# A change to a kernel

A Trainium2 kernel in Tile. Each change is traced through the code before it is run; then its result is given, and at the end why.

## The inputs

From the reference program:

~~~python
kernel_name = 'mk_adj_resnorm_d4_adj_256_214e18'
~~~

The reference program's inputs, by name, type and shape:

~~~text
x: float32 [4096, 256]
adj: int32 [4096, 4096]
L0_gnn_W: float32 [256, 256]
L0_gnn_a_src: float32 [4, 64]
L0_gnn_a_dst: float32 [4, 64]
L1_gnn_W: float32 [4, 256, 64]
L1_gnn_a: float32 [4, 128, 1]
L2_gnn_W1: float32 [256, 256]
L2_gnn_b1: float32 [256]
L2_gnn_W2: float32 [256, 256]
L2_gnn_b2: float32 [256]
L2_gnn_W3: float32 [256, 256]
L2_gnn_b3: float32 [256]
L2_gnn_a: float32 [2, 256]
L3_gnn_W: float32 [256, 256]
L3_gnn_a: float32 [512, 1]
L3_gnn_fc_W: float32 [512, 256]
~~~

## The kernel

This version passes the check below. Parts that the changes do not touch are left out, as marked.

~~~python
from contextlib import ExitStack
import concourse.bass as bass
import concourse.tile as tile
from concourse import mybir
from concourse.masks import make_identity
from concourse._compat import with_exitstack
F32 = mybir.dt.float32
F16 = mybir.dt.float16
BF16 = mybir.dt.bfloat16
FP8 = mybir.dt.float8e4
I32 = mybir.dt.int32
I8 = mybir.dt.int8
# ... lines 13 to 18 left out
P = 128
N = 4096
F = 256
NT = N // P
KT = F // P
BT = 4
W = BT * P
NB = NT // BT
JG = 8
NEG_SLOPE = 0.2
SLOPE = 1.0 - NEG_SLOPE
EPS = 1e-5
BANK = 512
SHIFT = 40.0
ONE = 56.0
H4, D4 = 4, 64
C4 = D4 + 1
VW = 2 * C4 * 3
# ... lines 37 to 40 left out
LEAD = 6
MIX = 17
# ... lines 43 to 46 left out
HEADS = (4, 4, 2, 2)
WIDTH = (65, 65, 129, 257)
VALS = tuple(h * w for h, w in zip(HEADS, WIDTH))
LOGS = (3, 3, 2, 1)
EXPS = (1, 1, 0, 0)
TERMS = tuple(a + b for a, b in zip(LOGS, EXPS))
ROW = tuple(v + 2 * t for v, t in zip(VALS, TERMS))
KEXP = 10.0
WHOLE = (0, 0, 3, 1)
# ... lines 56 to 83 left out
def kernel_body(ctx: ExitStack, tc: tile.TileContext, ins: dict, out: bass.AP):
    nc = tc.nc
    const = ctx.enter_context(tc.tile_pool(name="const", bufs=1))
    dram = ctx.enter_context(tc.tile_pool(name="xs", bufs=1, space=DRAM))
    ident = const.tile([P, P], F32, name="ident")
    make_identity(nc, ident)
    shared = {
# ... lines 91 to 93 left out
        "shift1": const.tile([P, 1], F32, name="shift1"),
        "shift2": const.tile([P, 1], F32, name="shift2"),
        "shift3": const.tile([4, 4], F32, name="shift3"),
        "zero": const.tile([4, 4], F32, name="zero"),
# ... lines 98 to 119 left out
class Program:
    def __init__(self, tc, ctx, ins, out, shared):
        self.tc, self.nc, self.ins, self.out, self.shared = tc, tc.nc, ins, out, shared
        self.ctx = ctx
        self.wpool = self.pool("w", 2)
        self.small = self.pool("small", 1)
        self.io = self.pool("pio", 2)
        self.g0 = self.pool("g0", 16)
        self.wp = self.pool("wp", 10)
        self.ld = self.pool("ld", 4)
        self.ep = self.pool("ep", 2)
        self.ptwo = [self.pool(f"ptwo{k}", 2, space=PSUM) for k in range(2)]
        self.pfour = self.pool("pfour", 4, space=PSUM)
        self.banks = self.pfour
    def pool(self, name, bufs, **kw):
        return self.ctx.enter_context(self.tc.tile_pool(name=name, bufs=bufs, **kw))
    @staticmethod
    def bank(pool):
        return pool.tile([P, BANK], F32, name="bank")
    def weights(self, n):
        nc, ins, H = self.nc, self.ins, HEADS[n]
        V = F if n < 3 else 2 * F
        wext = self.wpool.tile([P, KT, 2 * F + 4 * H4], F32, name="wext")
        ablks, nats, brow = [], [], None
        if n < 2:
            nc.sync.dma_start(out=wext[:, :, :F], in_=to_tiles(ins[f"W{n}T"]))
            for k, a in enumerate(("src", "dst")):
                ablk = self.small.tile([P, KT, H4], F32, name=f"ablk{k}")
                nc.vector.memset(ablk, 0.0)
                for h in range(H4):
                    r = slice((h % 2) * D4, (h % 2) * D4 + D4)
                    vec = ins["a0s" if k == 0 else "a0d"][h] if n == 0 else ins["a1"][h, k * D4:(k + 1) * D4]
                    load_vec(nc, ablk[r, h // 2, h:h + 1], vec)
                ablks.append(ablk)
                nats.append(ins[f"W{n}"])
        elif n == 2:
            nc.sync.dma_start(out=wext[:, :, :F], in_=to_tiles(ins["W23T"]))
            for k in range(2):
                ablk = self.small.tile([P, KT, 2], F32, name=f"ablk{k}")
                nc.vector.memset(ablk, 0.0)
                for h in range(2):
                    load_vec(nc, ablk[:, h, h:h + 1], ins["a2"][h, k * P:(k + 1) * P])
                ablks.append(ablk)
                nats.append(ins["W21" if k == 0 else "W22"])
            brow = self.small.tile([1, F + 3 * H], F32, name="brow")
            nc.sync.dma_start(out=brow[:, :F], in_=ins["b23"].rearrange("(o f) -> o f", o=1))
            ones = self.small.tile([1, P], F32, name="ones")
            nc.vector.memset(ones, 1.0)
            self.ones = ones
        else:
            fc = to_tiles(ins["fc3"])
            for k in range(2):
                nc.sync.dma_start(out=wext[:, :, k * F:(k + 1) * F], in_=fc[:, k * KT:(k + 1) * KT, :])
                ablk = self.small.tile([P, KT, 1], F32, name=f"ablk{k}")
                for q in range(KT):
                    load_vec(nc, ablk[:, q, 0:1], ins["a3"][(k * KT + q) * P:(k * KT + q + 1) * P])
                ablks.append(ablk)
                nats.append(ins["W3T"])
        T = TERMS[n]
        def scaled(dst, src, k):
            nc.vector.tensor_scalar(dst[:, k * T:(k + 1) * T], src, SLOPE, None, op0=ALU.mult)
            if k == 1:
                nc.vector.tensor_scalar(dst[:, 2 * T:3 * T], src, NEG_SLOPE, None, op0=ALU.mult)
                if n == 3:
                    nc.vector.tensor_scalar(dst[:, 3 * T:4 * T], src, -NEG_SLOPE, None, op0=ALU.mult)
        for k in range(2):
            nat = self.io.tile([P, KT, F], F32, name="nat")
            nc.sync.dma_start(out=nat, in_=to_tiles(nats[k]))
            for m in range(KT):
                pw = self.bank(self.banks)
                for q in range(KT):
                    nc.tensor.matmul(pw[:, :T], nat[:, q, m * P:(m + 1) * P], ablks[k][:, q, :],
                                     start=(q == 0), stop=(q == KT - 1))
                scaled(wext[:, m, V:], pw[:, :T], k)
            if n == 2:
                bcol = self.small.tile([P, KT], F32, name=f"bcol{k}")
                for q in range(KT):
                    load_vec(nc, bcol[:, q:q + 1], ins["b21" if k == 0 else "b22"][q * P:(q + 1) * P])
                pb = self.bank(self.banks)
                for q in range(KT):
                    nc.tensor.matmul(pb[:1, :T], bcol[:, q:q + 1], ablks[k][:, q, :],
# ... lines 201 to 249 stand in the diff
            return ctx.enter_context(tc.tile_pool(name=name, bufs=bufs))
        cst, rawp, mkp, ohp = pool("icst", 1), pool("raw", 4), pool("imk", 2), pool("oh", 8)
        wk, cmp_ = pool("iwk", 2), pool("cm", 3)
        iotaI = wk.tile([P, WMAX], I32, name="iotaI", bufs=1)
        nc.gpsimd.iota(iotaI, pattern=[[1, WMAX]], base=1, channel_multiplier=0)
        iota = cst.tile([P, WMAX], F16, name="iota")
        nc.vector.tensor_copy(iota, iotaI)
        node = cst.tile([P, NT], I32, name="node")
        nc.gpsimd.iota(node, pattern=[[P, NT]], base=0, channel_multiplier=1)
        dig = cst.tile([P, NT, 4], FP8, name="dig")
        nc.vector.memset(dig, 0.0)
        for k, sh in enumerate((8, 4, 0)):
            d = cst.tile([P, NT], I32, name=f"d{k}")
            nc.vector.tensor_scalar(d, node, sh, 15, op0=ALU.logical_shift_right, op1=ALU.bitwise_and)
            nc.vector.tensor_copy(dig[:, :, k], d, saturate=False)
        digw = dig.rearrange("p j c -> p (j c)").bitcast(I32)
        ones = cst.tile([P, P], BF16, name="ones")
        nc.vector.memset(ones, 1.0)
        tri = cst.tile([P, P], BF16, name="tri")
        nc.gpsimd.affine_select(out=tri, in_=ones, pattern=[[1, P]], compare_op=ALU.is_gt, fill=0.0,
                                base=0, channel_multiplier=-1)
        bt = cst.tile([P, BT, NT], BF16, name="bt")
        tot = cst.tile([P, BT], BF16, name="tot")
        nc.gpsimd.affine_select(out=tot, in_=ones[:, :BT], pattern=[[-NT, BT]], compare_op=ALU.is_ge, fill=0.0,
                                base=0, channel_multiplier=1)
        nc.gpsimd.affine_select(out=tot, in_=tot, pattern=[[NT, BT]], compare_op=ALU.is_ge, fill=0.0,
                                base=NT - 1, channel_multiplier=-1)
        full = tot.rearrange("p (t o) -> p t o", o=1)
        nc.vector.tensor_copy(bt, full.to_broadcast([P, BT, NT]))
        nc.gpsimd.affine_select(out=bt[:, :, :MIX], in_=bt[:, :, :MIX], pattern=[[NT, BT], [1, MIX]],
                                compare_op=ALU.is_gt, fill=0.0, base=0, channel_multiplier=-1)
        nc.vector.tensor_scalar(bt[:, :, MIX:], bt[:, :, MIX:], -1.0, None, op0=ALU.mult)
        nc.gpsimd.affine_select(out=bt[:, :, MIX:], in_=bt[:, :, MIX:], pattern=[[-NT, BT], [-1, NT - MIX]],
                                compare_op=ALU.is_ge, fill=0.0, base=-MIX, channel_multiplier=1)
# ... lines 284 to 287 left out
        for j in range(NT):
            m = 0
            while m < NT:
# ... lines 291 to 294 left out
                while e < NT and e != j and WINDOW[e, j] == WINDOW[m, j]:
                    e += 1
                a, n = WINDOW[m, j]
                nc.gpsimd.memset(lo[:, m:e, j], a * P - 1.0 - (CAP if j >= MIX else 0))
                nc.gpsimd.memset(wid[:, m:e, j], float(n * P))
                m = e
        total = cst.tile([P, NT], F32, name="total")
        bad = cst.tile([P, BT, NT], F32, name="bad")
        nc.vector.memset(bad, 0.0)
        class Block:
            def __init__(self, blk):
                self.blk = blk
                self.mk = mkp.tile([P, NT, BT, MC], U8, name="mk")
                self.red = wk.tile([P, BT, NT], F32, name="red")
            def prepare(self, part):
# ... lines 310 to 312 left out
                q0, q1 = part * JG, (part + 1) * JG
                for q in range(q0, q1, 2):
                    raw = rawp.tile([P, 2, W], I32, name="raw")
                    nc.sync.dma_start(out=raw, in_=ins["adjB"][blk, :, q:q + 2, :])
                    src = raw.rearrange("p j (t i) -> p j t i", t=BT)
                    nc.scalar.activation(mk[:, q:q + 2, :, :P], src, AF.Copy, scale=EDGE)
                nc.vector.tensor_copy(mkw[:, q0:q1, :, P // 4:],
                                      digw[:, q0:q1].rearrange("p (j t o) -> p j t o", t=1, o=1)
                                      .to_broadcast([P, JG, BT, 1]))
                nc.vector.tensor_reduce(self.red[:, :, q0:q1].rearrange("p t j -> p j t"),
                                        mkw[:, q0:q1, :, :P // 4], AX.X, ALU.max)
                if part == BT - 1:
                    self.places()
            def places(self):
                blk = self.blk
                if blk >= NB - max(WHOLE):
                    nc.sync.dma_start(out=shared["maskW"][blk], in_=self.mk)
# ... lines 330 to 333 left out
                pt = prog.bank(prog.pfour)
                nc.tensor.matmul(pt[:, :P], flat, ones, start=True, stop=True)
                totals = wk.tile([P, P], BF16, name="totals")
                nc.scalar.copy(totals, pt[:, :P])
                pq = prog.bank(prog.pfour)
# ... lines 339 to 347 left out
                nc.vector.tensor_tensor(here, here, hit, op=ALU.mult)
                nc.vector.tensor_copy(total[:, ms], pq[:, P:P + BT])
                for col in (wid[:, ms, :], None):
                    off = wk.tile([P, BT, NT], F32, name="off")
                    if col is None:
# ... lines 353 to 357 left out
            def pack(self, it):
                m, mk = self.blk * BT + it, self.mk
                cm = cmp_.tile([P, NP, P], U8, name="cm")
                nc.scalar.copy(cm[:, FRONT, :], mk[:, m, it, :P])
                order = [j for j in range(NT) if j != m]
                touches = {}
                for j in order:
                    a, n = WINDOW[m, j]
                    for k in range(a, a + n):
                        touches.setdefault(k // 3, []).append((j, k))
                accs = {}
                for j in order:
# ... lines 370 to 373 left out
                    for k in range(a, a + n):
                        b, s = divmod(k, 3)
                        if b not in accs:
                            accs[b] = prog.bank(prog.pfour)
                        nc.tensor.matmul(accs[b][:, s * MC:(s + 1) * MC], oh[:, (k - a) * P:(k - a + 1) * P],
                                         mk[:, j, it, :].bitcast(FP8), start=touches[b][0] == (j, k),
                                         stop=touches[b][-1] == (j, k), skip_group_check=True)
                        if touches[b][-1] == (j, k):
                            e = min(3, NG - 3 * b)
                            got = accs[b][:, :e * MC].rearrange("p (s c) -> p s c", c=MC)
                            o = 3 * b + (3 * b >= FRONT)
                            nc.scalar.activation(cm[:, o:o + e, :], got[:, :, :P], AF.Copy, scale=EDGE / 2.0)
                            nc.scalar.copy(self.num[:, it, 3 * b:3 * b + e, :], got[:, :, P:])
                nc.sync.dma_start(out=shared["maskC"][m], in_=cm)
                num = self.num[:, it]
                t = wk.tile([P, NG], F32, name="t")
                nc.vector.scalar_tensor_tensor(t, num[:, :, 0], 16.0, num[:, :, 1], op0=ALU.mult, op1=ALU.add)
                nc.vector.scalar_tensor_tensor(t, t, 16.0, num[:, :, 2], op0=ALU.mult, op1=ALU.add)
                nc.vector.tensor_scalar(shared["idx"][:, m, :FRONT], t[:, :FRONT], float(MIX * P - 1), None, op0=ALU.min)
                nc.vector.tensor_scalar(shared["idx"][:, m, FRONT:], t[:, FRONT:], float(N - 1), None, op0=ALU.min)
        prog = self
        block = Block(0)
        for part in range(BT):
            block.prepare(part)
            yield
        for blk in range(NB):
            following = Block(blk + 1) if blk + 1 < NB else None
            for it in range(BT):
                block.pack(it)
                if following is not None:
                    following.prepare(it)
                yield
            block = following
        col = wk.tile([P, 2], F32, name="col", bufs=1)
        nc.vector.tensor_reduce(col[:, 0:1], bad.rearrange("p m j -> p (m j)"), AX.X, ALU.max)
        nc.vector.tensor_scalar(total, total, float(CAP), None, op0=ALU.is_gt)
        nc.vector.tensor_reduce(col[:, 1:2], total, AX.X, ALU.max)
        nc.vector.tensor_tensor(col[:, 0:1], col[:, 0:1], col[:, 1:2], op=ALU.max)
        pf = self.bank(self.pfour)
        nc.tensor.transpose(pf[:1, :P], col[:, 0:1], shared["ident"])
        worst = wk.tile([1, 1], F32, name="worst", bufs=1)
        nc.vector.tensor_reduce(worst, pf[:1, :P], AX.X, ALU.max)
        nc.vector.tensor_copy(shared["flag"], worst)
    def run(self):
        ins, nc = self.ins, self.nc
        w0 = self.weights(0)
# ... lines 420 to 434 stand in the diff
                    next(lists)
                layer.part(m, 1)
            for _ in lists:
                pass
        self.g1 = self.pool("g1", 14)
        self.bk, self.vp, self.dp = self.pool("bk", 1), self.pool("vp", 6), self.pool("dp", 6)
        self.mwp = self.pool("mwp", 2)
        for n in (1, 2, 3):
            following = Layer(self, n)
            layer.close(following)
# ... lines 445 to 450 stand in the diff
        self.slots = {}
        self.accs = None
    def place(self, pos):
        L, n = self.layer, self.layer.n
        per = 1 if n == 3 else 2
        s = pos // per
        if s not in self.slots:
            pool = L.prog.g1 if n == 3 and pos >= HALF else L.prog.g0
            self.slots[s] = pool.tile([P, 2 * ROW[0]], F32, name="G")
        c = (pos % per) * ROW[n]
        return self.slots[s][:, c:c + ROW[n]]
    def load(self, half):
        L, m, n = self.layer, self.m, self.layer.n
        prog, nc, sh = L.prog, L.nc, L.shared
        if half == 0:
            self.S = prog.ld.tile([P, H4, P], F32, name="S")
            nc.sync.dma_start(out=self.S[:, :TERMS[n]], in_=sh["e"][n][m].partition_broadcast(P))
            self.mk = prog.ld.tile([P, NP, P], U8, name="mk")
            nc.sync.dma_start(out=self.mk, in_=sh["maskC"][m])
        else:
            self.y = L.load_x(m)
        for pos in range(HALF * half, HALF * (half + 1)):
            if pos == FRONT:
                nc.sync.dma_start(out=self.place(pos), in_=sh["v"][n][m * P:(m + 1) * P, :])
                continue
            t = pos - (pos > FRONT)
            nc.gpsimd.indirect_dma_start(
                out=self.place(pos), out_offset=None, in_=sh["v"][n][:NODES[t], :],
                in_offset=bass.IndirectOffsetOnAxis(ap=sh["idx"][:, m, t:t + 1], axis=0))
    def half(self, half):
        L, n, nc = self.layer, self.layer.n, self.layer.nc
        prog, sh, S = L.prog, L.shared, self.S
        H, Wd, V, T, A = HEADS[n], WIDTH[n], VALS[n], TERMS[n], LOGS[n]
        if self.accs is None:
            pool = prog.ptwo[1 if n == 3 and self.m % 2 else 0]
            self.accs = [prog.bank(pool) for _ in range(2 if n == 3 else 1)]
        accs = self.accs
        G = [self.place(half * HALF + k) for k in range(HALF)]
        mh = self.mk[:, half * HALF:(half + 1) * HALF, :]
        w = [prog.wp.tile([P, HALF, P], F32, name="w") for _ in range(H)]
        def d(k, h):
            return G[k][:, V + T + h:V + T + h + 1]
        if n == 3:
            for k in range(HALF):
                nc.scalar.activation(w[0][:, k, :], S[:, 0, :], AF.Relu, bias=d(k, 0))
            nc.scalar.activation(w[1], w[0], AF.Exp, scale=-1.0)
            nc.vector.tensor_tensor(w[1], w[1], mh, op=ALU.mult)
            nc.scalar.activation(w[0], w[0], AF.Exp, bias=sh["shift2"])
            nc.vector.tensor_tensor(w[0], w[0], mh, op=ALU.mult)
            heads = (1, 0)
        else:
            for h in range(A, T):
                for k in range(HALF):
                    nc.vector.tensor_scalar(w[h][:, k, :], S[:, h, :], d(k, h), LEAST, op0=ALU.mult, op1=ALU.max)
                nc.vector.tensor_tensor(w[h], w[h], mh, op=ALU.mult)
            for h in range(A):
                for k in range(HALF):
                    nc.scalar.activation(w[h][:, k, :], S[:, h, :], AF.Exp, bias=d(k, h))
                nc.vector.scalar_tensor_tensor(w[h], w[h], LEAST, mh, op0=ALU.max, op1=ALU.mult)
            heads = list(range(A, H)) + list(range(A))
        for h in heads:
            for k in range(HALF):
                pos = half * HALF + k
                how = dict(start=pos == 0 and (n == 3 or h == heads[0]), stop=pos == NP - 1, skip_group_check=True)
                v = G[k][:, h * Wd:(h + 1) * Wd]
                if n < 2:
                    nc.tensor.matmul(accs[0][:Wd, h * P:(h + 1) * P], v, w[h][:, k, :], **how)
# ... lines 518 to 532 stand in the diff
        self.layer.finish(self.m, self.accs[-1], self.y, z)
class Layer:
    def __init__(self, prog, n):
        self.prog, self.n, self.nc, self.shared = prog, n, prog.nc, prog.shared
        self.count = NT - WHOLE[n] * BT
        self.tiles = {}
        self.loaded = set()
# ... lines 540 to 546 stand in the diff
        return self.tiles[m]
    def load(self, m, half):
# ... lines 549 to 561 stand in the diff
            next(self.units, None)
# ... lines 563 to 601 stand in the diff
            following.tile(1).half(0)
            following.load(3, 0)
    def whole_rows(self):
        n, nc, prog, sh = self.n, self.nc, self.prog, self.shared
        H, Wd, T = HEADS[n], WIDTH[n], TERMS[n]
        groups = [range(H)] if n < 3 else [(0,), (1,)]
        for blk in range(NB - WHOLE[n], NB):
            tiles = range(blk * BT, (blk + 1) * BT)
            S = prog.bk.tile([P, T, BT, P], F32, name="Sw")
            for it, m in enumerate(tiles):
                nc.sync.dma_start(out=S[:, :, it, :], in_=sh["e"][n][m].partition_broadcast(P))
            zs = [None] * BT
            for heads in groups:
                accs = [prog.bank(prog.pfour) for _ in range(BT)]
                c0, c1 = heads[0] * Wd, (heads[-1] + 1) * Wd
                vs, mws = {}, {}
                def fetch(j):
                    if j >= NT:
                        return
                    if j % JG == 0:
                        mws[j] = prog.mwp.tile([P, JG, BT, MC], U8, name="mw")
                        nc.sync.dma_start(out=mws[j], in_=sh["maskW"][blk, :, j:j + JG])
                    vs[j] = prog.vp.tile([P, c1 - c0], F32, name="vw")
                    nc.sync.dma_start(out=vs[j], in_=sh["v"][n][j * P:(j + 1) * P, c0:c1])
                for j in range(4):
                    fetch(j)
                for j in range(NT):
                    fetch(j + 4)
                    mj = mws[j - j % JG][:, j % JG, :, :P]
                    v = vs.pop(j)
                    for h in heads:
                        p = prog.dp.tile([P, BT, P], F32, name="pw")
                        d = sh["d"][n][:, j, h if n < 3 else 0:h + 1 if n < 3 else 1]
                        if n < 3:
                            nc.scalar.activation(p, S[:, h], AF.Exp, bias=d)
                            nc.vector.scalar_tensor_tensor(p, p, LEAST, mj, op0=ALU.max, op1=ALU.mult)
                        else:
                            nc.scalar.activation(p, S[:, 0], AF.Relu, bias=d)
                            if h == 0:
                                nc.scalar.activation(p, p, AF.Exp, bias=sh["shift2"])
                            else:
                                nc.scalar.activation(p, p, AF.Exp, scale=-1.0)
                            nc.vector.tensor_tensor(p, p, mj, op=ALU.mult)
                        c = h * Wd - c0
                        for it in range(BT):
                            nc.tensor.matmul(accs[it][:, c:c + Wd], p[:, it, :], v[:, c:c + Wd],
                                             start=(j == 0 and h == heads[0]), stop=(j == NT - 1),
                                             skip_group_check=True)
                    yield
                if n == 3 and heads[0] == 0:
                    for it in range(BT):
                        zs[it] = self.positive(accs[it], whole=True)
# ... lines 654 to 662 stand in the diff
        self.nc.sync.dma_start(out=y, in_=src[m * P:(m + 1) * P, :])
        return y
    def norm(self, y):
        nc, ep = self.nc, self.prog.ep
        st = ep.tile([P, 6], F32, name="st")
        nc.vector.bn_stats(st, y)
        mv = ep.tile([P, 2], F32, name="mv")
        nc.vector.bn_aggr(mv, st)
        v = ep.tile([P, 1], F32, name="v")
        nc.vector.tensor_scalar(v, mv[:, 1:2], EPS, None, op0=ALU.add)
        b = ep.tile([P, 1], I32, name="b")
        nc.vector.tensor_scalar(b, v.bitcast(I32), 1, None, op0=ALU.logical_shift_right)
        nc.vector.tensor_scalar(b, b, -1.0, float(0x5F3759DF), op0=ALU.mult, op1=ALU.add)
        r = b.bitcast(F32)
        u = ep.tile([P, 1], F32, name="u")
        for _ in range(3):
            nc.vector.scalar_tensor_tensor(u, r, v, r, op0=ALU.mult, op1=ALU.mult)
            nc.vector.tensor_scalar(u, u, -0.5, 1.5, op0=ALU.mult, op1=ALU.add)
            nc.vector.tensor_tensor(r, r, u, op=ALU.mult)
        nc.vector.tensor_scalar(y, y, mv[:, 0:1], r, op0=ALU.subtract, op1=ALU.mult)
    def positive(self, acc, whole=False):
        nc, D, Wd = self.nc, WIDTH[3] - 1, WIDTH[3]
        rec = self.prog.ep.tile([P, 1], F32, name="recp")
        nc.vector.reciprocal(rec, acc[:, D:Wd])
        pool = self.prog.bk if whole else self.prog.ep
        z = pool.tile([P, F], F32, name="zw", bufs=BT) if whole else pool.tile([P, F], F32, name="z")
        nc.scalar.activation(z, acc[:, :D], AF.Copy, scale=rec)
        return z
    def finish(self, m, acc, y, z):
        n, nc, ep = self.n, self.nc, self.prog.ep
        H, Wd, V = HEADS[n], WIDTH[n], VALS[n]
        D = Wd - 1
        rec = ep.tile([P, H4], F32, name="rec")
        if n < 3:
            z = ep.tile([P, F], F32, name="z")
            a = acc[:, :V].rearrange("p (h c) -> p h c", h=H)
            r = rec[:, :H].rearrange("p (h o) -> p h o", o=1)
            nc.vector.reciprocal(r, a[:, :, D:])
            nc.vector.tensor_tensor(z.rearrange("p (h c) -> p h c", h=H), a[:, :, :D],
                                    r.to_broadcast([P, H, D]), op=ALU.mult)
            nc.vector.tensor_tensor(y, y, z, op=ALU.add)
        else:
            nc.vector.reciprocal(rec[:, 0:1], acc[:, D:Wd])
            nc.vector.tensor_scalar(rec[:, 0:1], rec[:, 0:1], -1.0, None, op0=ALU.mult)
            nc.vector.scalar_tensor_tensor(z, acc[:, :D], rec[:, 0:1], z, op0=ALU.mult, op1=ALU.add)
            e = ep.tile([P, F], F32, name="e")
            nc.vector.tensor_scalar(e, z, 0.0, None, op0=ALU.min)
            nc.scalar.activation(e, e, AF.Exp)
            nc.vector.scalar_tensor_tensor(y, z, 0.0, y, op0=ALU.max, op1=ALU.add)
            nc.vector.scalar_tensor_tensor(y, e, -1.0, y, op0=ALU.add, op1=ALU.add)
        self.norm(y)
        dst = self.prog.out if n == 3 else self.shared["x"][n + 1]
        nc.sync.dma_start(out=dst[m * P:(m + 1) * P, :], in_=y)
@with_exitstack
def dense_layers(ctx: ExitStack, tc: tile.TileContext, ins: dict, out: bass.AP, ident):
    nc = tc.nc
    const = ctx.enter_context(tc.tile_pool(name="dconst", bufs=1))
    wpool = ctx.enter_context(tc.tile_pool(name="w", bufs=2))
    once = ctx.enter_context(tc.tile_pool(name="once", bufs=1))
    srows = ctx.enter_context(tc.tile_pool(name="srows", bufs=5))
    small = ctx.enter_context(tc.tile_pool(name="small", bufs=1))
    node = ctx.enter_context(tc.tile_pool(name="node", bufs=2))
    vpool = ctx.enter_context(tc.tile_pool(name="v", bufs=1))
    mkpool = ctx.enter_context(tc.tile_pool(name="mk", bufs=6))
    work = ctx.enter_context(tc.tile_pool(name="work", bufs=3))
    mpool = ctx.enter_context(tc.tile_pool(name="m", bufs=3))
    xio = ctx.enter_context(tc.tile_pool(name="xio", bufs=2))
    dram = ctx.enter_context(tc.tile_pool(name="dxs", bufs=1, space=DRAM))
    pacc = ctx.enter_context(tc.tile_pool(name="pacc", bufs=6, space=PSUM))
    pmisc = ctx.enter_context(tc.tile_pool(name="pmisc", bufs=2, space=PSUM))
    ones = const.tile([1, P], F32, name="ones")
    nc.vector.memset(ones, 1.0)
# ... lines 735 to 739 left out
    vD = [None, dram.tile([H4, P, NT, VW], BF16, name="v1"),
# ... lines 741 to 755 left out
    def weights_heads4(wT, nat, src, dst):
        wext = wpool.tile([P, KT, F + 8], F32, name="wext")
# ... lines 758 to 771 left out
    def weights2():
        H = 2
        wext = wpool.tile([P, KT, F + 8], F32, name="wext")
        nc.sync.dma_start(out=wext[:, :, :F], in_=to_tiles(ins["W23T"]))
        brow = small.tile([1, F + 2 * H], F32, name="brow")
# ... lines 777 to 792 left out
    def weights3():
        wext = once.tile([P, KT, 2 * F + 2], F32, name="wext3")
# ... lines 795 to 803 left out
    class Nodes:
        def __init__(self, n, weights):
            self.n = n
            self.H = (4, 4, 2, 1)[n]
            self.wext, self.brow = weights
            H = self.H
            self.d = node.tile([P, NT, 4], F32, name="d")
            self.e = node.tile([P, NT, 4], F32, name="e")
            self.g = node.tile([P, NT, 4], F32, name="g")
            if n == 0:
                self.home()
        def home(self):
# ... lines 816 to 824 left out
            last = NT - BT
# ... lines 826 to 831 left out
        def project(self, x, blk):
            n, H = self.n, self.H
            stay = n == 0 or blk == NB - 1
            sblk = xio.tile([P, 4, BT], F32, name="sblk")
            for it in range(BT):
                j = blk * BT + it
                pt = psum_misc()
                for k in range(KT):
                    nc.tensor.transpose(pt[:, k * P:(k + 1) * P], x[:, it, k * P:(k + 1) * P], ident)
                xT = xio.tile([P, KT, P], F32, name="xT")
                nc.scalar.copy(xT, pt[:, :F].rearrange("p (k i) -> p k i", k=KT))
                def product(c0, c1):
                    pp = psum_misc()
                    for k in range(KT):
                        nc.tensor.matmul(pp[:, :c1 - c0], xT[:, k, :], self.wext[:, k, c0:c1],
                                         start=(k == 0), stop=(k == KT - 1 and self.brow is None))
                    if self.brow is not None:
                        nc.tensor.matmul(pp[:, :c1 - c0], ones, self.brow, start=False, stop=True)
                    return pp
                if n < 2:
                    pp = product(0, F + 2 * H)
                    self.terms(pp[:, F:F + H], pp[:, F + H:F + 2 * H], sblk, j, it)
                    self.split(pp, j, stay)
                elif n == 2:
                    pp = product(0, F + 2 * H)
                    self.terms(pp[:, F:F + H], pp[:, F + H:F + 2 * H], sblk, j, it)
                    t, jt = divmod(j, 16)
                    dst = self.v[t][:, jt, :] if stay else xio.tile([P, 258], F32, name="st")
# ... lines 860 to 864 left out
                else:
                    t, jt = divmod(j, 16)
                    for sign in range(2):
                        pp = product(0 if sign == 0 else 2 + F, 2 + F if sign == 0 else 2 + 2 * F)
                        c0 = 2 if sign == 0 else 0
# ... lines 870 to 872 left out
                        dst = self.v[tt][:, jt, :] if stay else xio.tile([P, F + 1], F32, name="st")
# ... lines 874 to 877 left out
            tiles = slice(blk * BT, (blk + 1) * BT)
            if n < 2:
                nc.scalar.activation(self.g[:, tiles, :], sblk.rearrange("p h t -> p t h"), AF.Exp, scale=-SLOPE)
            elif n == 2:
                nc.scalar.activation(self.e[:, tiles, :H], self.d[:, tiles, :H], AF.Exp, scale=NEG_SLOPE,
                                     bias=self.cshift(NEG_SLOPE))
            else:
                nc.scalar.activation(self.e[:, tiles, 0], self.d[:, tiles, 0], AF.Exp, scale=NEG_SLOPE,
                                     bias=self.cshift(NEG_SLOPE))
                nc.scalar.activation(self.e[:, tiles, 1], self.d[:, tiles, 1], AF.Exp, scale=NEG_SLOPE,
                                     bias=self.cshift(-NEG_SLOPE))
# ... lines 889 to 901 left out
        def terms(self, s, d, sblk, j, it):
            n, H = self.n, self.H
# ... lines 904 to 912 left out
        def split(self, pp, j, stay):
            V = xio.tile([P, H4, 2, C4], F32, name="V")
# ... lines 915 to 928 left out
            else:
                st = xio.tile([P, H4, VW], BF16, name="st")
                nc.scalar.copy(st.rearrange("p h (c a) -> p h a c", a=3), parts)
                nc.sync.dma_start(out=vD[self.n][:, :, j, :].rearrange("h p c -> p h c"), in_=st)
    def masks(n, blk):
        tiles = []
# ... lines 935 to 962 left out
    def norm(y):
        mv = xio.tile([P, BT, 2], F32, name="mv")
        for it in range(BT):
            st = xio.tile([P, 6], F32, name="bst")
# ... lines 967 to 974 left out
    def attend_bits(nodes, blk, h, mk, sb, y):
        accs = [pacc.tile([P, BANK], F32, name="acc") for _ in range(BT)]
# ... lines 977 to 1012 left out
    def attend_weights(nodes, blk, v, mk, sb):
# ... lines 1014 to 1016 left out
        accs = [pacc.tile([P, BANK], F32, name="acc") for _ in range(-(-BT // per))]
# ... lines 1018 to 1033 left out
        for b, acc in enumerate(accs):
# ... lines 1035 to 1038 left out
    def layer(nodes, following):
        n = nodes.n
        nxt = following() if following is not None else None
# ... lines 1042 to 1087 left out
def kernel(**inputs):
# ... lines 1089 to 1116 left out
    arrays, ins = {}, {}
    for name, v in laid.items():
        v = _np.ascontiguousarray(v)
        arrays[f"in_{name}_dram"] = v
        ins[name] = nc.dram_tensor(f"in_{name}_dram", v.shape, _mybir.dt.from_np(v.dtype),
# ... lines 1122 to 1127 left out
~~~

## The check

Each version is built for the chip and then run in the instruction-level simulator with its race detector on. The run must end, and the outputs must be finite and agree with the reference within bounds. A version can fail by a data race, a semaphore race, a deadlock, NaN or inf, wrong values, a read of memory that it has not written, or a refusal by the build. The simulator fills memory that was never written with NaN and refuses most reads of bytes that still belong to an earlier tile. Tile gives a tile its slot at its first write; tiles of one tag take their slots in the order in which the code first writes them, while other ready work may be reordered; a deadlock over slots is found when the kernel is built.

## Change 1, to the kernel above

~~~diff
--- before.py
+++ after.py
@@ -201,49 +201,6 @@
                                      start=(q == 0), stop=(q == KT - 1))
                 scaled(brow[:, V:], pb[:1, :T], k)
         return wext, brow
-    def project(self, n, weights, x, m):
-        nc, H, D = self.nc, HEADS[n], WIDTH[n] - 1
-        wext, brow = weights
-        V = F if n < 3 else 2 * F
-        pt = self.bank(self.banks)
-        for k in range(KT):
-            nc.tensor.transpose(pt[:, k * P:(k + 1) * P], x[:, k * P:(k + 1) * P], self.shared["ident"])
-        xT = self.io.tile([P, KT, P], F32, name="xT")
-        nc.scalar.copy(xT, pt[:, :F].rearrange("p (k i) -> p k i", k=KT))
-        def product(c0, c1):
-            pp = self.bank(self.banks)
-            for k in range(KT):
-                nc.tensor.matmul(pp[:, :c1 - c0], xT[:, k, :], wext[:, k, c0:c1],
-                                 start=(k == 0), stop=(k == KT - 1 and brow is None))
-            if brow is not None:
-                nc.tensor.matmul(pp[:, :c1 - c0], self.ones, brow, start=False, stop=True)
-            return pp
-        T, A = TERMS[n], LOGS[n]
-        row = self.io.tile([P, ROW[n]], F32, name="row")
-        vals = row[:, :VALS[n]].rearrange("p (h c) -> p h c", h=H)
-        terms = row[:, VALS[n]:].rearrange("p (k t) -> p k t", k=2)
-        if n < 3:
-            prods = [(product(0, V + 2 * T + H), 0, H)]
-        else:
-            prods = [(product(0, F), 0, 1), (product(F, 2 * F + 2 * T + H), 1, 2)]
-        sc = prods[-1][0][:, F:]
-        nc.scalar.activation(vals[:, :, D:], sc[:, 2 * T:2 * T + H].rearrange("p (h o) -> p h o", o=1), AF.Exp)
-        st = sc[:, :2 * T].rearrange("p (k t) -> p k t", k=2)
-        nc.vector.tensor_copy(terms[:, :, :A], st[:, :, :A])
-        if WHOLE[n]:
-            nc.vector.tensor_copy(self.shared["d"][n][:, m, :], st[:, 1, :])
-        if EXPS[n]:
-            nc.scalar.activation(terms[:, :, A:], st[:, :, A:], AF.Exp, bias=self.shared["shift1"])
-        for pp, h0, h1 in prods:
-            nc.vector.tensor_tensor(vals[:, h0:h1, :D], pp[:, :F].rearrange("p (h c) -> p h c", h=h1 - h0),
-                                    vals[:, h0:h1, D:].to_broadcast([P, h1 - h0, D]), op=ALU.mult)
-        nc.sync.dma_start(out=self.shared["v"][n][m * P:(m + 1) * P, :], in_=row)
-        pe = self.bank(self.banks)
-        nc.tensor.transpose(pe[:T, :P], terms[:, 0, :], self.shared["ident"])
-        erow = self.io.tile([4, P], F32, name="erow")
-        shift = self.shared["shift3"] if n < 3 else self.shared["zero"]
-        nc.scalar.activation(erow[:T, :], pe[:T, :P], AF.Identity, bias=shift[:T, A:A + 1])
-        nc.sync.dma_start(out=self.shared["e"][n][m], in_=erow[:T, :])
     def lists(self, ctx):
         tc, nc, ins, shared = self.tc, self.nc, self.ins, self.shared
         def pool(name, bufs):
@@ -420,15 +377,18 @@
         layer = Layer(self, 0)
         with ExitStack() as ctx:
             lists = self.lists(ctx)
-            xin = ctx.enter_context(self.tc.tile_pool(name="xin", bufs=3))
-            for m in range(NT):
-                if m < BT:
+            xin = ctx.enter_context(self.tc.tile_pool(name="xin", bufs=4))
+            line = []
+            for m in range(NT + 5):
+                if m < BT or (m % BT == 0 and m < (LEAD + 1) * BT):
                     next(lists)
-                elif m % BT == 0 and m < (LEAD + 1) * BT:
-                    next(lists)
-                x = xin.tile([P, F], F32, name="x")
-                nc.sync.dma_start(out=x, in_=ins["x"][m * P:(m + 1) * P, :])
-                self.project(0, w0, x, m)
+                if m < NT:
+                    x = xin.tile([P, F], F32, name="x")
+                    nc.sync.dma_start(out=x, in_=ins["x"][m * P:(m + 1) * P, :])
+                    line.append(Projection(self, 0, w0, x, m, (self.ptwo[0], self.ptwo[1], self.pfour)))
+                for k, step in enumerate(Projection.STEPS):
+                    if 0 <= m - k < NT:
+                        step(line[m - k])
             for m in range(NT):
                 layer.part(m, 0)
                 if m + LEAD < NT:
@@ -445,6 +405,65 @@
             following.steps()
             layer = following
         layer.close(None)
+class Projection:
+    def __init__(self, prog, n, weights, x, m, banks=None):
+        self.prog, self.n, self.weights, self.x, self.m = prog, n, weights, x, m
+        self.nc, self.shared = prog.nc, prog.shared
+        self.banks = banks or (prog.banks,) * 3
+    def transpose(self):
+        self.pt = self.prog.bank(self.banks[0])
+        for k in range(KT):
+            self.nc.tensor.transpose(self.pt[:, k * P:(k + 1) * P], self.x[:, k * P:(k + 1) * P],
+                                     self.shared["ident"])
+    def copy(self):
+        self.xT = self.prog.io.tile([P, KT, P], F32, name="xT")
+        self.nc.scalar.copy(self.xT, self.pt[:, :F].rearrange("p (k i) -> p k i", k=KT))
+    def multiply(self):
+        nc, n, H, T = self.nc, self.n, HEADS[self.n], TERMS[self.n]
+        wext, brow = self.weights
+        def product(c0, c1):
+            pp = self.prog.bank(self.banks[1])
+            for k in range(KT):
+                nc.tensor.matmul(pp[:, :c1 - c0], self.xT[:, k, :], wext[:, k, c0:c1],
+                                 start=(k == 0), stop=(k == KT - 1 and brow is None))
+            if brow is not None:
+                nc.tensor.matmul(pp[:, :c1 - c0], self.prog.ones, brow, start=False, stop=True)
+            return pp
+        if n < 3:
+            self.prods = [(product(0, F + 2 * T + H), 0, H)]
+        else:
+            self.prods = [(product(0, F), 0, 1), (product(F, 2 * F + 2 * T + H), 1, 2)]
+    def row(self):
+        nc, n, sh = self.nc, self.n, self.shared
+        H, D, T, A, m = HEADS[n], WIDTH[n] - 1, TERMS[n], LOGS[n], self.m
+        row = self.prog.io.tile([P, ROW[n]], F32, name="row")
+        vals = row[:, :VALS[n]].rearrange("p (h c) -> p h c", h=H)
+        self.terms = row[:, VALS[n]:].rearrange("p (k t) -> p k t", k=2)
+        sc = self.prods[-1][0][:, F:]
+        nc.scalar.activation(vals[:, :, D:], sc[:, 2 * T:2 * T + H].rearrange("p (h o) -> p h o", o=1), AF.Exp)
+        st = sc[:, :2 * T].rearrange("p (k t) -> p k t", k=2)
+        nc.vector.tensor_copy(self.terms[:, :, :A], st[:, :, :A])
+        if WHOLE[n]:
+            nc.vector.tensor_copy(sh["d"][n][:, m, :], st[:, 1, :])
+        if EXPS[n]:
+            nc.scalar.activation(self.terms[:, :, A:], st[:, :, A:], AF.Exp, bias=sh["shift1"])
+        for pp, h0, h1 in self.prods:
+            nc.vector.tensor_tensor(vals[:, h0:h1, :D], pp[:, :F].rearrange("p (h c) -> p h c", h=h1 - h0),
+                                    vals[:, h0:h1, D:].to_broadcast([P, h1 - h0, D]), op=ALU.mult)
+        nc.sync.dma_start(out=sh["v"][n][m * P:(m + 1) * P, :], in_=row)
+    def edge(self):
+        self.pe = self.prog.bank(self.banks[2])
+        self.nc.tensor.transpose(self.pe[:TERMS[self.n], :P], self.terms[:, 0, :], self.shared["ident"])
+    def store(self):
+        n, nc, T = self.n, self.nc, TERMS[self.n]
+        erow = self.prog.io.tile([4, P], F32, name="erow")
+        shift = self.shared["shift3"] if n < 3 else self.shared["zero"]
+        nc.scalar.activation(erow[:T, :], self.pe[:T, :P], AF.Identity, bias=shift[:T, LOGS[n]:LOGS[n] + 1])
+        nc.sync.dma_start(out=self.shared["e"][n][self.m], in_=erow[:T, :])
+    STEPS = (transpose, copy, multiply, row, edge, store)
+    def all(self):
+        for step in self.STEPS:
+            step(self)
 class RowTile:
     def __init__(self, layer, m):
         self.layer, self.m = layer, m
@@ -518,15 +537,18 @@
                 else:
                     a = accs[h][:, :Wd] if n == 3 else accs[0][:, h * Wd:(h + 1) * Wd]
                     nc.tensor.matmul(a, w[h][:, k, :], v, **how)
+    def copy(self):
+        L = self.layer
+        if L.n < 2:
+            self.aT = L.prog.ep.tile([C4, H4, P], F32, name="aT")
+            L.nc.scalar.copy(self.aT, self.accs[0][:C4, :].rearrange("p (h i) -> p h i", h=H4))
     def back(self):
-        L, nc = self.layer, self.layer.nc
+        L = self.layer
         if L.n >= 2:
             return
-        aT = L.prog.ep.tile([C4, H4, P], F32, name="aT")
-        nc.scalar.copy(aT, self.accs[0][:C4, :].rearrange("p (h i) -> p h i", h=H4))
         acc = L.prog.bank(L.prog.ptwo[1])
         for h in range(H4):
-            nc.tensor.transpose(acc[:, h * C4:(h + 1) * C4], aT[:, h, :], L.shared["ident"][:C4, :C4])
+            L.nc.tensor.transpose(acc[:, h * C4:(h + 1) * C4], self.aT[:, h, :], L.shared["ident"][:C4, :C4])
         self.accs = [acc]
     def finish(self):
         z = self.layer.positive(self.accs[0]) if self.layer.n == 3 else None
@@ -540,7 +562,9 @@
         self.units = self.whole_rows()
         self.total = WHOLE[n] * NT * (1 if n < 3 else 2)
         self.used = 0
-        self.nxt = None
+        self.nxt = self.proj = self.stored = None
+        self.ready = []
+        self.step = 0
     def tile(self, m):
         if m not in self.tiles:
             self.tiles[m] = RowTile(self, m)
@@ -549,13 +573,15 @@
         if m < self.count and (m, half) not in self.loaded:
             self.loaded.add((m, half))
             self.tile(m).load(half)
-    def project(self, m):
-        if self.n < 3 and m >= 0:
-            t = self.tiles.pop(m)
-            self.prog.banks = self.prog.ptwo[1] if self.n in (0, 2) else self.prog.pfour
-            self.prog.project(self.n + 1, self.nxt, t.y, m)
+    def set_banks(self):
+        self.prog.banks = self.prog.ptwo[1] if self.n in (0, 2) else self.prog.pfour
+    def projection(self, m):
+        if self.n == 3 or m < 0:
+            return None
+        self.set_banks()
+        return Projection(self.prog, self.n + 1, self.nxt, self.tiles.pop(m).y, m)
     def whole(self, step):
-        while self.used < self.total and self.used < self.total * (step + 1) / (2 * self.count - 4):
+        while self.used < self.total and self.used < self.total * (step + 1) / (2 * self.count - 6):
             next(self.units)
             self.used += 1
         if self.used == self.total:
@@ -563,39 +589,98 @@
     def part(self, m, part):
         if part == 0:
             if m == 2 and self.n < 3:
-                self.prog.banks = self.prog.ptwo[1] if self.n in (0, 2) else self.prog.pfour
+                self.set_banks()
                 self.nxt = self.prog.weights(self.n + 1)
             for q in (m, m + 1):
                 for half in range(2):
                     self.load(q, half)
+        if WHOLE[self.n]:
+            self.half_with_whole(m, part)
+        elif part == 0:
+            self.proj = self.projection(m - 2)
+            if self.proj is not None:
+                self.proj.transpose()
             if self.tile(m).accs is None:
                 self.tile(m).half(0)
-            self.project(m - 2)
+            if self.stored is not None:
+                self.stored.store()
+                self.stored = None
+            if self.proj is not None:
+                self.proj.copy()
+            if m >= 1:
+                self.tile(m - 1).copy()
+            if self.proj is not None:
+                self.proj.multiply()
             if m >= 1:
                 self.tile(m - 1).back()
         else:
             self.tile(m).half(1)
+            if self.proj is not None:
+                self.proj.row()
             if m >= 1:
                 self.tile(m - 1).finish()
+            if self.proj is not None:
+                self.proj.edge()
+                self.stored = self.proj
+    def half_with_whole(self, m, part):
+        proj = None
+        self.step = 2 * m + part
+        if self.ready and self.ready[0][0] < self.step:
+            _, y, row = self.ready.pop(0)
+            self.set_banks()
+            proj = Projection(self.prog, self.n + 1, self.nxt, y, row)
+            proj.transpose()
+        if part == 1 or self.tile(m).accs is None:
+            self.tile(m).half(part)
+        if self.stored is not None:
+            self.stored.store()
+            self.stored = None
+        if proj is not None:
+            proj.copy()
+            proj.multiply()
+        if part == 1 and m >= 1:
+            self.tile(m - 1).finish()
+            self.ended(self.tile(m - 1).y, m - 1)
         self.whole(2 * m + part)
+        if proj is not None:
+            proj.row()
+            proj.edge()
+            self.stored = proj
+    def ended(self, y, m):
+        if self.n < 3:
+            self.ready.append((self.step + 1, y, m))
     def steps(self):
         for m in range(self.count):
             for part in range(2):
                 self.part(m, part)
     def close(self, following):
         last = self.count - 1
-        self.project(last - 1)
+        if self.stored is not None:
+            self.stored.store()
         if following is not None:
             following.load(0, 0)
-            if self.n < 2:
+        if WHOLE[self.n]:
+            for _ in self.units:
+                pass
+            self.tile(last).finish()
+            self.ended(self.tile(last).y, last)
+            if following is not None:
                 following.tile(0).half(0)
-        self.tile(last).back()
-        self.tile(last).finish()
-        if self.n == 2:
+            for _, y, m in self.ready:
+                Projection(self.prog, self.n + 1, self.nxt, y, m).all()
+        else:
+            proj = self.projection(last - 1)
+            proj.transpose()
             following.tile(0).half(0)
-        for _ in self.units:
-            pass
-        self.project(last)
+            proj.copy()
+            self.tile(last).copy()
+            proj.multiply()
+            self.tile(last).back()
+            proj.row()
+            self.tile(last).finish()
+            proj.edge()
+            proj.store()
+            self.projection(last).all()
         if following is not None:
             for m in (1, 2):
                 following.load(m, 0)
@@ -654,9 +739,7 @@
             for it, m in enumerate(tiles):
                 y = self.load_x(m)
                 self.finish(m, accs[it], y, zs[it])
-                if n < 3:
-                    prog.banks = prog.ptwo[1]
-                    prog.project(n + 1, self.nxt, y, m)
+                self.ended(y, m)
     def load_x(self, m):
         y = self.prog.ld.tile([P, F], F32, name="y", bufs=6)
         src = self.prog.ins["x"] if self.n == 0 else self.shared["x"][self.n]
~~~

### Trace

1. Hunks in order.
- `Program.project` goes.
- `run`: `xin` goes from 3 to 4 slots. The first projection becomes a six-stage line over `ptwo[0]`, `ptwo[1]`, `pfour`.
- New class `Projection`: same tags in `io` (`xT`, `row`, `erow`), same DRAM `v` and `e`, same `d`.
- `RowTile.back` splits off `copy` (tag `aT`).
- `Layer.__init__`: new `proj`, `stored`, `ready`, `step`. `project` becomes `set_banks` and `projection`. The pacing of `whole` divides by `2 * self.count - 6`.
- `part` is reordered, `half_with_whole` and `ended` are new, `close` is rewritten.
- `whole_rows` queues its rows through `ended` instead of projecting them at once.

2. Names. `STEPS` holds plain functions, called as `step(line[m - k])` with an object. No attribute (`pt`, `xT`, `prods`, `terms`, `pe`) hides a method. `self.prog.ones` is set by `weights(2)` before any projection with `brow`. Operands are those of the removed method, so engine and memory choices are unchanged: ScalarE and VectorE read PSUM, TensorE writes it.

3. First loop, trip m: `transpose(m)`, `copy(m-1)`, `multiply(m-2)`, `row(m-3)`, `edge(m-4)`, `store(m-5)`. In `ptwo[0]`, pt(m) is written while pt(m-1) waits for its copy: two slots, and pt(m-2) was copied on the trip before. pp in `ptwo[1]`: pp(m-2) and pp(m-3), two slots. `xT`: copy(m-1) beside xT(m-2), two slots. `row`: row(m-3) beside row(m-4), which `edge` still reads, two slots. The last trip, m = 36, stores row 31. x(m) is released by its transpose, so four slots suffice.

4. Does pe in `pfour` block the lists? On entry to `next(lists)` one pe, of m-5, awaits `store`. `pack` may want all four banks. The store is a ScalarE read with only an `erow` slot to gain. It does not depend on the accumulators, so it can go ahead of them. No cycle.

5. Layer 0 steady state, all in `ptwo[1]` with two slots. First writes run pt, pp, acc (`back`), pe. pp needs the previous pe's slot, freed by `self.stored.store()` just before. acc needs pt's, freed by `self.proj.copy()`. pe needs pp's, freed by `row()`. The next pt needs acc's, freed by `finish()`. Each release precedes its claimant. Layer 1 uses `pfour` for the projection, with room to spare.

6. Layer 2 has `WHOLE` 3, so count = 32 - 12 = 20 and steps run 0 to 39. The projection to layer 3 needs pt, two pp and pe in `ptwo[1]`. Both pp slots come from the stored pe and from pt, released by `store` and `copy` before `multiply`. pe follows `row`. This closes.

7. The `y` tag has six slots, and a finished block now holds four of them until projected. A block ends at step 11 (m = 5): live are y4 (ready), y5, y6, w0, w1, w2, and w3 needs a seventh. y4's transpose comes at step 13 in code. It needs only y4, finished earlier, and the chain of earlier projections in `ptwo[1]`. None of those waits for w3, so it can be scheduled ahead. y7 then needs w0's projection, y8 needs w1's; same reasoning. No cycle.

8. How far behind does the queue run at the end of layer 2? `ended` pushes `self.step + 1`, and `self.ready[0][0] < self.step` pops one entry per step, at the earliest two steps after the push. Total = 96, pace 96·(step+1)/34. The 65th unit falls in step 22 (64.94, so `used` reaches 65), where the second block's four rows are pushed. The pops then run: 23: row 9; 24 to 27: four block rows; 28: row 10; 29: row 11; 30: row 12; 31: row 13; 32: none (tag 32); 33: row 14. Step 33 reaches exactly 96, so the third block finishes there. The queue after it is row 15 and four block rows, all tagged 34. Step 34: no pop. 35: pop row 15, push row 16. 36 and 37: two block rows, push row 17 at 37. 38 and 39: the last two block rows, push row 18 at 39. `close(following)` thus starts with rows 16, 17 and 18 unprojected, and row 19 joins them.

9. Order inside `close` for layer 2: `following.load(0, 0)`, the rest of the units, `self.tile(last).finish()`, `following.tile(0).half(0)`, and only then `Projection(...).all()` over rows 16 to 19. `load(0, 0)` gathers from `sh["v"][3][:NODES[t], :]` with `sh["idx"][:, 0, t]`. The only writer of v[3] rows 16·128 to 20·128 - 1 is the `row` step of those later projections.

10. Can the gather of half 0 touch tile 16? The front indices are clipped by `float(MIX * P - 1)` = 2175, the last node of tile 16 (2048 to 2175), so front packs serve tiles 0 to 16. `bt` and `lo` split at `MIX` = 17 likewise. Neighbours of tile 0 lying in tile 16 can therefore be placed in a front pack. The values of `NODES`, `HALF` and `FRONT` are left out. The own row is inserted at pos `FRONT`, and columns split there, which fits `FRONT` at the half boundary. If `HALF` were well below `FRONT`, tile 16 could fall to the second half. That is the remaining doubt.

11. Was this safe before? The removed code ran `self.project(m - 2)` in each part 0 and `self.project(last - 1)` before `following.load(0, 0)`. Only row 19 was pending, above the limit of 17 tiles. In the new code layers 0 and 1 leave only rows 30 and 31, also above 17. Layer 2 alone leaves row 16, inside the limit.

12. What does the machine do? The gather precedes the write in code, so dependency tracking orders the write after the read. There is no race: the gather returns bytes nothing has written, provided v[3] is a DRAM tile of its own (allocation left out). The simulator fills such bytes with NaN. They enter `half` as `bias=d(k, 0)`, through Relu and Exp, and as matmul operand `v`; a mask product of NaN with 0 does not restore a number. `accs` for tile 0 of layer 3 would carry NaN into `norm` and the output.

13. Remaining: in layer 3 `ended` adds nothing, `ready` stays empty, and `close(None)` finishes tile 27. `following.load(1, 0)` and later loads follow the projections.

14. Weighing. Slots and banks close. The fault is the early gather in layer 2's `close`, ahead of row 16's projection. It holds on every schedule because code order fixes it, given that half 0 reaches tile 16, which the clip at 2175 strongly indicates. The forecast is NaN from unwritten rows of v[3]; reporting as an unwritten read comes second.

Verdict before the run: it produces NaN or inf (chance of passing: 17 in 100).

### Result

The version produced NaN or inf.

~~~text
NonfiniteError: vals3_78 has 9288 nan elements, 14.0625% of the runs that the gather moves
~~~

## Trying a fix

Steps 8 to 10 found this fault. `ROW[3]` is 516, so 9288 NaNs are 18 rows, 18/128 = 14.0625% of one gather; `vals3_78` is likely `v[3]`. Rows 16 to 18 must be projected before `following.load(0, 0)`; row 19 can remain behind.

~~~diff
--- before.py
+++ after.py
@@ -658,4 +658,7 @@
         if self.stored is not None:
             self.stored.store()
+        while self.ready:
+            _, y, m = self.ready.pop(0)
+            Projection(self.prog, self.n + 1, self.nxt, y, m).all()
         if following is not None:
             following.load(0, 0)
~~~

Row 16 of `v[3]` is now written before the gather in code order, so the gather waits for it; the later loop projects only row 19. Layers 0, 1 and 3 have an empty `ready`. Each `all()` closes within the two slots of `ptwo[1]`, and the `y` slots are released earlier, so no new cycle is expected. What remains is a fault hidden behind the NaN in layer 3, or a front list reaching further than tile 16. Chance of passing: 90 in 100.

The patched version passed the check.

The run confirms that projecting the queued rows before `following.load(0, 0)` cures the fault; the patched version was not run on a chip. "Rows 16 to 18 must be projected" is stronger than the printed lines bear out: by the clip at 2175, which ends with tile 16, front packs need only row 16 of these. That half 0 holds only front packs rests on the left-out `HALF` and `FRONT`. If it does, the patch adds more order than is needed, and gives up the place of rows 17 and 18 behind the load and `following.tile(0).half(0)`.

## Why change 1 failed

The rule is that a read written ahead of its producer stays ahead: Tile orders the later write after the earlier read and does not turn them round, so `close` itself fixes the order. The old `close` was protected because at that load only row 19 was unprojected, beyond the front limit. A chip would be harmed: the gather would take whatever bytes DRAM held (not run).

The trace in hindsight. Steps 8 to 10 decided it and hold: the queue count, the load ahead of the projections, and the clip at 2175. Recounting the pops from step 11 to 39 gives the same queue.

Step 10 rested on the left-out `HALF`, `FRONT` and `NODES`. The failing run settles that a gather met unwritten rows. The patched version moves rows 16, 17 and 18 together, so its pass does not single out row 16; that reading rests on the clip and on the left-out `HALF` and `FRONT`.

Step 12's path through `half` to the output was not reached: the check stopped at the gather's own data. No second fault was named. The patched version keeps the slot and bank order of steps 3 to 7 and passes, so their doubts over deadlock close.

To carry over. When a change defers producers into a queue, count what is still queued where the next stage first reads, and compare those rows with all the rows that the read can reach.
